# A change to a kernel

A Trainium2 kernel in Tile for eight cores. Each change is traced through the code before it is run; then its result is given, and at the end why.

## The inputs

From the reference program:

~~~python
kernel_name = 'mk_seq_postln_d1_jaxref_r8_7a7bdb'
~~~

The reference program's inputs, by name, type and shape, before any split over the cores:

~~~text
L0_attn_x: bfloat16 [4, 1024, 128]
L0_attn_time_decay: bfloat16 [128]
L0_attn_time_first: bfloat16 [128]
L0_attn_time_mix_k: bfloat16 [1, 1, 128]
L0_attn_time_mix_v: bfloat16 [1, 1, 128]
L0_attn_time_mix_r: bfloat16 [1, 1, 128]
L0_attn_W_key: bfloat16 [128, 128]
L0_attn_W_value: bfloat16 [128, 128]
L0_attn_W_receptance: bfloat16 [128, 128]
L0_attn_W_output: bfloat16 [128, 128]
L0_ffn_centroids: bfloat16 [8, 128]
L0_ffn_routing_bias: bfloat16 [8]
L0_ffn_Wfc_r: bfloat16 [8, 512, 128]
L0_ffn_Wproj_r: bfloat16 [8, 128, 512]
L0_ffn_Wfc_sh: bfloat16 [2, 512, 128]
L0_ffn_Wproj_sh: bfloat16 [2, 128, 512]
~~~

## The kernel

This version passes the check below. Parts that the changes do not touch are left out, as marked.

~~~python
import numpy as np
import concourse.bass as bass
import concourse.tile as tile
from concourse import mybir
BF = mybir.dt.bfloat16
F32 = mybir.dt.float32
I32 = mybir.dt.int32
U32 = mybir.dt.uint32
ALU = mybir.AluOpType
ACT = mybir.ActivationFunctionType
ENG = mybir.EngineType
ALL8 = ("core_a", "core_b", "hbm")
GROUPS = [list(range(8))]
T = 512
NG = 4
C = 128
NC = T // C
RCLAMP = 40.0
def input_shard_spec():
    return {
        "L0_attn_x": (("core_a", "core_b"), None, None),
        "L0_ffn_Wfc_r": (ALL8, None, None),
        "L0_ffn_Wproj_r": (ALL8, None, None),
        "L0_ffn_Wfc_sh": (None, ALL8, None),
        "L0_ffn_Wproj_sh": (None, None, ALL8),
    }
def kernel(tc, ins, outs):
    nc = tc.nc
    V, S, P_, G = nc.vector, nc.scalar, nc.tensor, nc.gpsimd
    out = outs[0]
    x = ins["L0_attn_x"]
    def vec(n):
        t = ins["L0_attn_" + n]
        v = t[0, 0, :] if len(t.shape) == 3 else t[:]
        return v.rearrange("(p o) -> p o", o=1)
    with (
        tc.sbuf_pool(name="const", bufs=1) as cp,
        tc.sbuf_pool(name="work", bufs=1) as wp,
        tc.sbuf_pool(name="hbuf", bufs=6) as hb_pool,
        tc.psum_pool(name="pup", bufs=3) as pu,
        tc.psum_pool(name="pone", bufs=5) as po,
        tc.manual_schedule(engines={ENG.PE, ENG.DVE, ENG.Activation, ENG.Pool, ENG.SP}),
    ):
        def const(shape, dt, name):
            return cp.tile(shape, dt, name=name)
        def one(shape, dt, name):
            return po.tile(shape, dt, name=name, tag="one")
        def upt(shape, dt, name):
            return pu.tile(shape, dt, name=name, tag="up")
        x0 = const([128, NG, 128], BF, "x0")
        x1h = const([128, NG, 128], BF, "x1h")
        wraw = const([128, 4, 128], BF, "wraw")
        vecs = {n: const([128, 1], BF, n) for n in ("time_decay", "time_first", "time_mix_k", "time_mix_v", "time_mix_r")}
        pidt = const([128, 1], U32, "pidt")
        fraw = const([128, 5, 128], BF, "fraw")
        praw = const([128, 5, 128], BF, "praw")
        craw = const([8, 128], BF, "craw")
        biasb = const([128, 8], BF, "biasb")
# ... lines 59 to 67 left out
        def load_vec(eng, n):
            eng.dma_start(out=vecs[n][:], in_=vec(n))
        def load_w(i, n):
            nc.sync.dma_start(out=wraw[:, i, :], in_=ins["L0_attn_W_" + n][:, :])
        S.dma_start(out=pidt[:], in_=nc.partition_id_tensor[:, :].partition_broadcast(128))
        S.dma_start(out=x1h[:], in_=x[0, T : 2 * T, :].rearrange("(p g) c -> p g c", g=NG))
# ... lines 74 to 84 left out
        def eye(t):
            G.memset(t[:], 0.0)
            G.affine_select(
                out=t[:], in_=t[:], compare_op=ALU.not_equal, fill=1.0, base=0, pattern=[[-1, 128]], channel_multiplier=1
            )
# ... lines 90 to 118 left out
        def warm(n):
            for _ in range(n):
                P_.matmul(spin[:], dz[:, 0:128], dz[:], start=True, stop=True)
        warm(4)
        pe, dve, act, pool = "pe", "dve", "act", "pool"
        ops, order_in = {}, []
        def op(key, eng, dur, fn, deps=(), due=None, ring=None, uses=(), at=0.0):
            ops[key] = dict(eng=eng, dur=dur, fn=fn, deps=list(deps), due=due, ring=ring, uses=uses, at=at)
            order_in.append(key)
# ... lines 128 to 139 left out
        wcol = const([128, 1], F32, "wcol")
        rampw = const([128, T], F32, "rampw")
        uw = const([128, 1], F32, "uw")
        rlim = const([128, 1], F32, "rlim")
        zn = wp.tile([128, T], F32, name="zn")
        noend = const([128, 1], F32, "noend")
        eb = const([128, 1], F32, "eb")
        O = wp.tile([128, T + 1], F32, name="O")
        ez = wp.tile([128, T], F32, name="ez")
        zj = wp.tile([128, T], F32, name="zj")
# ... lines 150 to 154 left out
        d = wp.tile([128, T], F32, name="d")
        dpos = wp.tile([128, T], F32, name="dpos")
        dneg = wp.tile([128, T], F32, name="dneg")
        dlim = wp.tile([128, T], F32, name="dlim")
        A2 = wp.tile([128, T], F32, name="A2")
        B2 = wp.tile([128, T], BF, name="B2")
        R = wp.tile([128, T], BF, name="R")
        Q = wp.tile([128, T + 1], F32, name="Q")
        P = wp.tile([128, T + 1], F32, name="P")
        vs = wp.tile([128, T], BF, name="vs")
        tr = wp.tile([128, T], F32, name="tr")
        Bv = wp.tile([128, T], BF, name="Bv")
        num = wp.tile([128, T], F32, name="num")
        den = wp.tile([128, T], F32, name="den")
        lnd = wp.tile([128, T], F32, name="lnd")
        rec = wp.tile([128, T], F32, name="rec")
        rw = wp.tile([128, T], BF, name="rw")
        r0 = wp.tile([128, C], F32, name="r0")
        sr0 = wp.tile([128, C], F32, name="sr0")
        ps = {}
        def cols(c):
            return slice(c * C, (c + 1) * C), slice(c * C + 1, (c + 1) * C + 1), slice(c * C, c * C + 1)
        def scan_q(c):
            s, s1, c0 = cols(c)
            V.tensor_tensor_scan(Q[:, s1], A2[:, s], B2[:, s], Q[:, c0], op0=ALU.mult, op1=ALU.add)
        def scan_p(c):
            s, s1, c0 = cols(c)
            V.tensor_tensor_scan(P[:, s1], A2[:, s], Bv[:, s], P[:, c0], op0=ALU.mult, op1=ALU.add)
        def wkv_den(c, eng):
            s = cols(c)[0]
            eng.tensor_add(den[:, s], R[:, s], Q[:, s])
        def wkv_num(c, eng):
            s = cols(c)[0]
            eng.tensor_add(num[:, s], num[:, s], P[:, s])
        def wkv_rec(c):
            s = cols(c)[0]
            V.reciprocal(rec[:, s], den[:, s])
        def wkv_bv(c, eng):
            s = cols(c)[0]
            eng.tensor_mul(Bv[:, s], B2[:, s], vs[:, s])
        def wkv_rv(c, eng):
            s = cols(c)[0]
            eng.tensor_mul(num[:, s], R[:, s], vs[:, s])
        def wkv3(c):
            s = slice(c * C, (c + 1) * C)
            V.tensor_mul(rw[:, s], num[:, s], rec[:, s])
        biasf = const([128, 8], F32, "biasf")
        cc2 = const([128, 2, 8], BF, "cc2")
        wc2 = const([128, 2, 8], BF, "wc2")
        def split(dst, src, scale):
            V.tensor_scalar(dst[:, 0, :], src, scale, None, op0=ALU.mult)
            V.scalar_tensor_tensor(dst[:, 1, :], src, scale, dst[:, 0, :], op0=ALU.mult, op1=ALU.subtract)
        live = {}
        def cent1():
            live["cent"] = one([128, 2, 8], F32, "cent")
            P_.matmul(live["cent"][:, 0, :], center[:], centT[:], start=True, stop=True)
        def cent2():
            split(cc2, live["cent"][:, 0, :], 1.0)
        def cent3():
            for h in range(2):
                P_.matmul(live["cent"][:, 1, :], wraw[:, 3, :], cc2[:, h, :], start=(h == 0), stop=(h == 1))
        def cent4():
            split(wc2, live["cent"][:, 1, :], 0.5)
        gath = const([128, NC, 8, 128], BF, "gath")
        x1 = [const([128, 128], F32, f"x1_{c}") for c in range(NC)]
        x1T = [const([128, 128], BF, f"x1T_{c}") for c in range(NC)]
        acc = [const([128, 128], F32, f"acc_{c}") for c in range(NC)]
        cws = [const([128, 8], F32, f"cw_{c}") for c in range(NC)]
        outt = [const([128, 128], BF, f"outt_{c}") for c in range(NC)]
        def ln_mv(tag):
            return const([128, 2], F32, "mv" + tag)
        def ln_stats(src, mv, tag):
            st = const([128, 6], F32, "st" + tag)
            V.bn_stats(st[:], src)
            V.bn_aggr(mv[:], st[:])
        def ln_rstd(mv, tag, act):
            rs = cp.tile([128, 2], F32, name="rs" + tag)
            if act:
                S.activation(rs[:, 0:1], mv[:, 1:2], ACT.Ln, bias=epsb[:])
                S.activation(rs[:, 1:2], rs[:, 0:1], ACT.Exp, scale=-0.5)
            else:
                V.tensor_scalar(rs[:, 0:1], mv[:, 1:2], 1e-5, None, op0=ALU.add)
                G.tensor_tensor(rs[:, 1:2], rs[:, 0:1], mhalf[:], op=ALU.pow)
            return rs
        def ln_norm(dst, src, mv, rs, eng=V):
            eng.tensor_scalar(dst, src, mv[:, 0:1], rs[:, 1:2], op0=ALU.subtract, op1=ALU.mult)
        def pre_a(c):
            pre = one([128, 136], F32, f"pre{c}")
            zp = pre[:, 0:128]
            P_.matmul(zp, xoT[:, 1 + c * C : 1 + (c + 1) * C], ident[:], start=True, stop=False)
            P_.matmul(zp, rw[:, c * C : (c + 1) * C], wo[:], start=False, stop=True)
            live["pre", c] = pre
            route_a(c)
        def bn1(c):
            live["st", c] = const([128, 6], F32, f"sta{c}")
            V.bn_stats(live["st", c][:], live["pre", c][:, 0:128])
        def bn2(c):
            live["mv", c] = const([128, 2], F32, f"mva{c}")
            V.bn_aggr(live["mv", c][:], live["st", c][:])
        def bn3(c):
            live["rs", c] = const([128, 2], F32, f"rsa{c}")
            V.tensor_scalar(live["rs", c][:, 0:1], live["mv", c][:, 1:2], 1e-5, None, op0=ALU.add)
        def bn4(c):
            rs = live["rs", c]
            G.tensor_tensor(rs[:, 1:2], rs[:, 0:1], mhalf[:], op=ALU.pow)
        def pre_c(c):
            ln_norm(x1[c][:], live["pre", c][:, 0:128], live["mv", c], live["rs", c])
        def pre_d(c):
            live["xtp", c] = one([128, 128], F32, f"xtp{c}")
            P_.transpose(live["xtp", c][:], x1[c][:], identf[:])
        def pre_e(c, e):
            (S.copy if e == act else V.tensor_copy)(x1T[c][:], live["xtp", c][:])
        def route_a(c):
            rp = live["pre", c][:, 128:136]
            cs = slice(c * C, (c + 1) * C)
            for h in range(2):
                P_.matmul(rp, xoT[:, 1 + c * C : 1 + (c + 1) * C], cc2[:, h, :], start=(h == 0), stop=False)
            for h in range(2):
                P_.matmul(rp, rw[:, cs], wc2[:, h, :], start=False, stop=(h == 1))
        def route_b(c):
            bal = const([128, 8], F32, f"bal{c}")
            V.scalar_tensor_tensor(
                bal[:], live["pre", c][:, 128:136], live["rs", c][:, 1:2], biasf[:], op0=ALU.mult, op1=ALU.add
            )
            live["bal", c] = bal
        def route_max(c):
            m8 = const([128, 8], F32, f"m8{c}")
            V.max(m8[:], live["bal", c][:])
            live["m8", c] = m8
        def route_sel(c):
            sel = const([128, 8], F32, f"sel{c}")
            V.tensor_scalar(sel[:], live.pop(("bal", c))[:], live.pop(("m8", c))[:, 1:2], 0.5, op0=ALU.is_ge, op1=ALU.mult)
            live["sel", c] = sel
        def route_th(c):
            th = const([128, 8], F32, f"th{c}")
            S.activation(th[:], live["pre", c][:, 128:136], ACT.Tanh, scale=live["rs", c][:, 1:2])
            live["th", c] = th
        def route_sum(c):
            th, sel = live["th", c], live["sel", c]
            sth = const([128, 8], F32, f"sth{c}")
            ts = const([128, 1], F32, f"ts{c}")
            V.tensor_tensor_reduce(
                out=sth[:], in0=sel[:], in1=th[:], scale=-0.5, scalar=0.0, op0=ALU.mult, op1=ALU.add, accum_out=ts[:]
            )
            live["route", c] = (th, sel, ts)
        def route_c(c):
            th, sel, ts = live["route", c]
            t2 = const([128, 8], F32, f"t2{c}")
            S.activation(t2[:], th[:], ACT.Tanh, scale=0.5, bias=ts[:])
            live["t2", c] = t2
        def route_d(c):
            th, sel, ts = live.pop(("route", c))
            V.scalar_tensor_tensor(cws[c][:], live.pop(("t2", c))[:], 1.0, sel[:], op0=ALU.add, op1=ALU.mult)
        units = [(c, u) for c in range(NC) for u in (range(10) if c < NC - 1 else (2, 3, 4, 5, 6, 7, 8, 9, 0, 1))]
        def up(i):
            c, u = units[i]
            ps = upt([128, 4, C], F32, "up")
            for q in range(4):
                w = wsh[:, u * 4 + q, 0, :] if u < 2 else wrf[:, u - 2, q, :]
                P_.matmul(ps[:, q, :], w, x1T[c][:], start=True, stop=True)
            live["ps", i] = ps
        def gelu(i):
            hb = hb_pool.tile([128, 4, C], BF, name="hb", tag="hb")
            S.activation(hb[:], live.pop(("ps", i))[:], ACT.Gelu)
            live["hb", i] = hb
        def accinit(c):
            V.scalar_tensor_tensor(acc[c][:], x1[c][:], 2.0, live["accp"][:], op0=ALU.mult, op1=ALU.add)
        def groups(c):
            return [(e, 1) for e in range(8)] if c == NC - 1 else [(0, 4), (4, 4)]
        def down(i):
            c, u = units[i]
            hb = live.pop(("hb", i))
            if u < 2:
                if u == 0:
                    live["accp"] = one([128, 128], F32, f"accp{c}")
                accp = live["accp"]
                for q in range(4):
                    P_.matmul(accp[:], hb[:, q, :], wsh[:, u * 4 + q, 1, :], start=(u == 0 and q == 0), stop=(u == 1 and q == 3))
                return
            e = u - 2
            for e0, n in groups(c):
                if e0 <= e < e0 + n:
                    break
            if e == e0:
                live["pd"] = one([128, n, 128], F32, "pd")
            pd = live["pd"]
            for q in range(4):
                P_.matmul(pd[:, e - e0, :], hb[:, q, :], wrp[:, e, q, :], start=(q == 0), stop=(q == 3))
            if e != e0 + n - 1:
                return
            live["pd", c, e0] = pd
        def combine1(c, e):
            V.scalar_tensor_tensor(
                acc[c][:], live.pop(("pd", c, e))[:, 0, :], cws[c][:, e : e + 1], acc[c][:], op0=ALU.mult, op1=ALU.add
            )
        def comb1(c, e0):
            prod = const([128, 4, 128], F32, f"prod{c}_{e0}")
            V.tensor_tensor(
                prod[:], live["pd", c, e0][:], cws[c][:, e0 : e0 + 4].unsqueeze(2).to_broadcast([128, 4, 128]), op=ALU.mult
            )
            live["prod", c, e0] = prod
        def comb2(c, e0, eng):
            prod = live["prod", c, e0]
            eng.tensor_add(prod[:, 0:2, :], prod[:, 0:2, :], prod[:, 2:4, :])
        def comb3(c, e0, eng):
            prod = live["prod", c, e0]
            eng.tensor_add(prod[:, 0, :], prod[:, 0, :], prod[:, 1, :])
        def comb4(c, e0, eng):
            eng.tensor_add(acc[c][:], acc[c][:], live["prod", c, e0][:, 0, :])
        def fin1(c):
            live["stb", c] = const([128, 6], F32, f"stb{c}")
            V.bn_stats(live["stb", c][:], acc[c][:])
        def fin2(c):
            live["mvb", c] = const([128, 2], F32, f"mvb{c}")
            V.bn_aggr(live["mvb", c][:], live["stb", c][:])
        def fin3(c):
            live["rsb", c] = const([128, 2], F32, f"rsb{c}")
            V.tensor_scalar(live["rsb", c][:, 0:1], live["mvb", c][:, 1:2], 1e-5, None, op0=ALU.add)
        def fin4(c):
            rs = live["rsb", c]
            G.tensor_tensor(rs[:, 1:2], rs[:, 0:1], mhalf[:], op=ALU.pow)
        def rstd1(key, mvkey, c):
            live[key, c] = const([128, 2], F32, f"{key}{c}")
            S.activation(live[key, c][:, 0:1], live[mvkey, c][:, 1:2], ACT.Ln, bias=epsb[:])
        def rstd2(key, c):
            S.activation(live[key, c][:, 1:2], live[key, c][:, 0:1], ACT.Exp, scale=-0.5)
        def fin5(c, eng):
            ln_norm(outt[c][:], acc[c][:], live["mvb", c], live["rsb", c], eng)
        def fin6(c):
            with tc.collective(replica_groups=GROUPS, shared_outs=[gath[:, c]], sems=1) as cc:
                (rs_,) = cc.sems
                inc = cc.remote_dma_broadcast_einops(gath[:, c], outt[c][:], remote_sem=rs_, repeat="R p f -> S p R f")
                cc.wait_inc(rs_, inc, acquire=[gath[:, c]])
            o4 = out[:, :, :].rearrange("b (s c p) d -> c p (b s) d", p=C, s=2)
            nc.sync.dma_start(out=o4[c], in_=gath[:, c])
        def on(engines):
            return V if engines == dve else S
        def copy_on(dst, src):
            def run(e):
                (V.tensor_copy if e == dve else S.copy)(dst, src())
            return run
        def mul_on(dst, src, scale):
            def run(e):
                if e == dve:
                    V.tensor_scalar(dst, src(), scale, None, op0=ALU.mult)
                else:
                    S.activation(dst, src(), ACT.Copy, scale=scale)
            return run
        def mul_on2(dst, src, scale):
            def run(e):
                if e == act:
                    S.activation(dst, src, ACT.Identity, scale=scale)
                else:
                    V.tensor_scalar(dst, src, scale, None, op0=ALU.mult)
            return run
        def vg(e):
            return V if e == dve else G
        dp = (dve, pool)
        def untok(dst, name):
            S.copy(dst[:, 1:].rearrange("c (p g) -> c p g", g=NG), ps[name][:].rearrange("c (g p) -> c p g", g=NG))
        def tpx_():
            ps["tpx"] = upt([128, T], BF, "tpx")
            for g in range(NG):
                P_.transpose(ps["tpx"][:, g * 128 : (g + 1) * 128], x0[:, g, :], ident[:])
        def txo_():
            t = ps["txo"] = upt([128, T], F32, "txo")
            for g in range(NG):
                P_.matmul(t[:, g * 128 : (g + 1) * 128], x0[:, g, :], i0[:], start=True, stop=False)
                P_.matmul(t[:, g * 128 : (g + 1) * 128], x1h[:, g, :], i1[:], start=False, stop=True)
        def wtrans(i, n):
            ps["tp" + n] = one([128, 128], BF, "tpw" + n)
            P_.transpose(ps["tp" + n][:], wraw[:, i, :], ident[:])
        def proj(n, w, src):
            ps[n] = one([128, T], F32, n)
            P_.matmul(ps[n][:], w1[w][:], src[:, 1 : T + 1], start=True, stop=False)
            P_.matmul(ps[n][:], w2[w][:], src[:, 0:T], start=False, stop=True)
        def mix(n, eng, h):
            if h == 0:
                eng.tensor_copy(mixf[n][:, 0:1], vecs["time_mix_" + n][:])
            else:
                eng.tensor_scalar(mixf[n][:, 1:2], vecs["time_mix_" + n][:], -1.0, 1.0, op0=ALU.mult, op1=ALU.add)
        def tpw5(name, raw):
            ps[name] = upt([128, 5, 128], BF, name)
            for i in range(5):
                P_.transpose(ps[name][:, i, :], raw[:, (i + 4) % 5, :], ident[:])
# ... lines 440 to 454 left out
        TS = lambda out, in0, s1, s2=None, op0=ALU.mult, op1=None: (
# ... lines 456 to 463 left out
        op("i0", dve, 0.26, lambda: V.scalar_tensor_tensor(
            i0[:], ident[:], f[:], ident[:], op0=ALU.mult, op1=ALU.subtract, reverse1=True), ["f"])
        op("xpT", act, 0.48, lambda: untok(xpT, "tpx"), ["tpx"], uses=[("tpx",)])
        op("txo", pe, 0.86, txo_, ["i0", "i1"], ring=("up", ("txo",)), uses=[("txo",)], at=12.2)
        op("xoT0", dve, 0.13, lambda: TS(xoT[:, 0:1], xpT[:, T : T + 1], f[:]), ["xpT", "f"])
        op("xoT", act, 0.48, lambda: untok(xoT, "txo"), ["txo", "xoT0"], uses=[("txo",)])
        op("tpk", pe, 0.11, lambda: wtrans(0, "k"), ring=("one", ("tpk",)), uses=[("tpk",)], at=11.55)
        op("wcol0", act, 0.09, lambda: S.activation(wcol[:], vecs["time_decay"][:], ACT.Exp), at=12.3)
        op("wcol", dve, 0.07, lambda: TS(wcol[:], wcol[:], -1.0), ["wcol0"])
        for h in range(2):
            op(("mixk", h), dve, 0.07, lambda h=h: mix("k", V, h), at=11.7)
            op(("wk", h), dve, 0.19, lambda h=h: TS((w1, w2)[h]["k"][:], ps["tpk"][:], mixf["k"][:, h : h + 1]),
               [("mixk", h), "tpk"], uses=[("tpk",)])
        op("nf", dve, 0.07, lambda: TS(nf[:], f[:], -1.0), ["f"])
        op("ob", dve, 0.07, lambda: TS(ob[:], f[:], -1.0, 1e38, op0=ALU.add, op1=ALU.mult), ["f"])
        op("rampw", either, (0.61, 0.4), mul_on2(rampw[:], ramp[:], wcol[:]), ["wcol"])
        op("kp", pe, 0.85, lambda: proj("kp", "k", xpT), [("wk", 0), ("wk", 1), "xpT"], ring=("one", ("kp",)), uses=[("kp",)])
        op("k", pe, 0.43, lambda: proj("k", "k", xoT), [("wk", 0), ("wk", 1), "xoT"], ring=("one", ("k",)), uses=[("k",)])
        op("tpv", pe, 0.06, lambda: wtrans(1, "v"), ring=("one", ("tpv",)), uses=[("tpv",)], at=12.7)
        op("tpr", pe, 0.06, lambda: wtrans(2, "r"), ring=("one", ("tpr",)), uses=[("tpr",)], at=13.4)
        op("uw", dve, 0.07, lambda: V.tensor_add(uw[:], vecs["time_first"][:], wcol[:]), ["wcol"], at=13.8)
        op("rlim", dve, 0.07, lambda: TS(rlim[:], uw[:], -1.0, RCLAMP, op0=ALU.mult, op1=ALU.add), ["uw"])
        for h in range(2):
            op(("mixv", h), dp, (0.07, 0.15), lambda e, h=h: mix("v", vg(e), h), at=13.0)
            op(("wv", h), either, 0.25, lambda e, h=h: mul_on((w1, w2)[h]["v"][:], lambda: ps["tpv"][:], mixf["v"][:, h : h + 1])(e),
               [("mixv", h), "tpv"], uses=[("tpv",)])
            op(("mixr", h), dp, (0.07, 0.15), lambda e, h=h: mix("r", vg(e), h), at=14.65)
            op(("wr", h), dp, (0.1, 0.57), lambda e, h=h: vg(e).tensor_scalar((w1, w2)[h]["r"][:], wrT[:], mixf["r"][:, h : h + 1], None, op0=ALU.mult),
               [("mixr", h), "wrT"])
        op("wrT", either, 0.18, copy_on(wrT[:], lambda: ps["tpr"][:]), ["tpr"], uses=[("tpr",)])
        op("v", pe, 0.43, lambda: proj("v", "v", xoT), [("wv", 0), ("wv", 1), "xoT"], ring=("one", ("v",)), uses=[("v",)])
        op("vp", pe, 0.43, lambda: proj("vp", "v", xpT), [("wv", 0), ("wv", 1), "xpT"], ring=("one", ("vp",)), uses=[("vp",)])
        op("r", pe, 0.43, lambda: proj("r", "r", xoT), [("wr", 0), ("wr", 1), "xoT"], ring=("one", ("r",)), uses=[("r",)])
        op("zn", dve, 0.62, lambda: V.tensor_tensor_reduce(
            out=zn[:], in0=ps["kp"][:], in1=rampw[:], scale=-1.0, scalar=3e38, op0=ALU.add, op1=ALU.min, accum_out=noend[:]),
            ["kp", "rampw"], uses=[("kp",)])
        op("O0", dve, 0.13, lambda: TS(O[:, 0:1], noend[:], nf[:], ob[:], op0=ALU.mult, op1=ALU.add), ["zn", "nf", "ob"])
        op("eb", dve, 0.07, lambda: V.tensor_add(eb[:], noend[:], ob[:]), ["zn", "ob"])
        op("ez", act, 0.7, lambda: S.activation(ez[:], zn[:], ACT.Exp, scale=-1.0, bias=eb[:], accum_out=Q[:, 0:1]), ["eb"])
        op("zj", dve, 0.62, lambda: V.scalar_tensor_tensor(
            zj[:], ez[:], 1.0, ps["vp"][:], op0=ALU.mult, op1=ALU.mult, accum_out=P[:, 0:1]), ["ez", "vp"], uses=[("vp",)])
        op("tpf", pe, 0.28, lambda: tpw5("tpf", fraw), ring=("up", ("tpf",)), uses=[("tpf",)], at=13.2)
        op("tpq", pe, 0.28, lambda: tpw5("tpq", praw), ring=("up", ("tpq",)), uses=[("tpq",)], at=14.3)
        op(("wm", 0), either, 0.18, copy_on(wmine[:, 0, :], lambda: ps["tpf"][:, 0, :]), ["tpf"], uses=[("tpf",)])
        op(("wm", 1), either, 0.18, copy_on(wmine[:, 1, :], lambda: ps["tpq"][:, 0, :]), ["tpq"], uses=[("tpq",)])
        def words(dst, src):
            def run(e):
                if e == dve:
                    V.tensor_copy(dst().rearrange("p k f -> p (k f)").bitcast(I32), src().rearrange("p k f -> p (k f)").bitcast(I32))
                else:
                    S.copy(dst(), src())
            return run
        op(("wm", 2), either, (0.48, 0.4), words(lambda: wmine[:, 2:6, :], lambda: ps["tpf"][:, 1:5, :]), ["tpf"], uses=[("tpf",)])
        op(("wm", 3), either, (0.48, 0.4), words(lambda: wmine[:, 6:10, :], lambda: ps["tpq"][:, 1:5, :]), ["tpq"], uses=[("tpq",)])
        op(("send", 0), pool, 0.6, lambda: send(0), [("wm", 0), ("wm", 1)], due=16.3)
        op(("send", 1), pool, 0.6, lambda: send(1), [("wm", 2), ("send", 0)], due=18)
        op(("send", 2), pool, 0.6, lambda: send(2), [("wm", 3), ("send", 1)], due=19.5)
        for h, lo, hi, z in (("A", 0, C, 1.0), ("B", C, T, 2.0)):
            s = slice(lo, hi)
            big = h == "B"
            op("O" + h, dve, 0.91 if big else 0.38, lambda lo=lo, hi=hi: V.tensor_tensor_scan(
                O[:, lo + 1 : hi + 1], wcol[:].to_broadcast([128, hi - lo]), ps["k"][:, lo:hi], O[:, lo : lo + 1],
                op0=ALU.add, op1=ALU.max), ["k", "OA" if big else "O0"], uses=[("k",)])
            op("d" + h, dve, 0.53 if big else 0.26, lambda s=s: V.scalar_tensor_tensor(
                d[:, s], O[:, s], wcol[:], ps["k"][:, s], op0=ALU.add, op1=ALU.subtract, reverse1=True), ["O" + h], uses=[("k",)])
            op("dneg" + h, dve, 0.27 if big else 0.14, lambda s=s: TS(dneg[:, s], d[:, s], 0.0, op0=ALU.min), ["d" + h])
            op("dpos" + h, dve, 0.27 if big else 0.14, lambda s=s: TS(dpos[:, s], d[:, s], 0.0, op0=ALU.max), ["d" + h])
            op("dlim" + h, dve, 0.33 if big else 0.2, lambda s=s: TS(dlim[:, s], d[:, s], rlim[:], op0=ALU.min), ["d" + h, "rlim"])
            op("B2" + h, act, 0.41 if big else 0.2, lambda s=s: S.activation(B2[:, s], dneg[:, s], ACT.Exp), ["dneg" + h])
            op("A2" + h, act, 0.41 if big else 0.2, lambda s=s: S.activation(A2[:, s], dpos[:, s], ACT.Exp, scale=-1.0), ["dpos" + h])
            op("R" + h, act, 0.51 if big else 0.29, lambda s=s: S.activation(R[:, s], dlim[:, s], ACT.Exp, bias=uw[:]), ["dlim" + h, "uw"])
            op("vs" + h, either, 0.4 if big else 0.18, copy_on(vs[:, s], lambda s=s: ps["v"][:, s]), ["v"], uses=[("v",)])
        op(("bv", 0), dp, (0.14, 0.38), lambda e: wkv_bv(0, vg(e)), ["B2A", "vsA"])
        op(("rv", 0), dp, (0.2, 0.38), lambda e: wkv_rv(0, vg(e)), ["RA", "vsA"])
        op(("q", 0), dve, 0.38, lambda: scan_q(0), ["A2A", "B2A", "ez"])
        op(("p", 0), dve, 0.38, lambda: scan_p(0), ["A2A", ("bv", 0), "zj"])
        op(("den", 0), dp, (0.2, 0.41), lambda e: wkv_den(0, vg(e)), [("q", 0), "RA"])
        op(("num", 0), dp, (0.2, 0.41), lambda e: wkv_num(0, vg(e)), [("p", 0), ("rv", 0)])
        op("r0", dve, 0.2, lambda: TS(r0[:], ps["r"][:, sA], -41.0, op0=ALU.max), ["r"], uses=[("r",)])
        op("r1", act, 0.2, lambda: S.activation(r0[:], r0[:], ACT.Exp, scale=-1.0), ["r0"])
        op("r2", act, 0.29, lambda: S.activation(r0[:], r0[:], ACT.Ln, bias=oneb[:]), ["r1"])
        op("sr", act, 0.29, lambda: S.activation(sr0[:], r0[:], ACT.Exp, scale=-1.0, bias=ln2[:]), ["r2"])
        op(("ntr", 0), dp, (0.2, 0.41), lambda e: vg(e).tensor_mul(num[:, sA], num[:, sA], sr0[:]), [("num", 0), "sr"])
        op("lnd", act, 0.2, lambda: S.activation(lnd[:, sA], den[:, sA], ACT.Ln), [("den", 0)])
        op(("rec", 0), act, 0.2, lambda: S.activation(rec[:, sA], lnd[:, sA], ACT.Exp, scale=-1.0), ["lnd"])
        op(("rw", 0), dve, 0.2, lambda: wkv3(0), [("ntr", 0), ("rec", 0)])
        op("tpo", pe, 0.06, lambda: wtrans(3, "o"), ring=("one", ("tpo",)), uses=[("tpo",)], at=15.4)
        op("wo", either, 0.18, mul_on(wo[:], lambda: ps["tpo"][:], 0.5), ["tpo"], uses=[("tpo",)])
        def cps_():
            ps["cps"] = one([128, 8], BF, "cps")
            P_.transpose(ps["cps"][:], craw[:], ident[0:8, 0:8])
        op("cps", pe, 0.03, cps_, ring=("one", ("cps",)), uses=[("cps",)], at=15.6)
        op("centT", either, 0.08, copy_on(centT[:], lambda: ps["cps"][:]), ["cps"], uses=[("cps",)])
        op("cent1", pe, 0.03, cent1, ["centT"], ring=("one", ("cent",)), uses=[("cent",)])
        op("cent2", dve, 0.35, cent2, ["cent1"], uses=[("cent",)])
        op("cent3", pe, 0.03, cent3, ["cent2"], uses=[("cent",)], at=15.4)
        op("cent4", dve, 0.35, cent4, ["cent3"], uses=[("cent",)])
        op("biasf", dp, (0.07, 0.19), lambda e: vg(e).tensor_scalar(biasf[:], biasb[:], 0.5, None, op0=ALU.mult), at=16.3)
        op(("zp", 0), pe, 0.22, lambda: pre_a(0), [("rw", 0), "wo", "cent4"], ring=("one", ("pre", 0)), uses=[("pre", 0)])
        op(("bn1", 0), dve, 0.2, lambda: bn1(0), [("zp", 0)], uses=[("pre", 0)])
        op(("bn2", 0), dve, 0.07, lambda: bn2(0), [("bn1", 0)])
        op(("bn3", 0), act, 0.19, lambda: rstd1("rs", "mv", 0), [("bn2", 0)])
        op(("bn4", 0), act, 0.19, lambda: rstd2("rs", 0), [("bn3", 0)])
        op(("norm", 0), dve, 0.32, lambda: pre_c(0), [("bn4", 0)], uses=[("pre", 0)])
        op(("xtp", 0), pe, 0.14, lambda: pre_d(0), [("norm", 0)], ring=("one", ("xtp", 0)), uses=[("xtp", 0)])
        op(("x1T", 0), either, (0.18, 0.2), lambda e: pre_e(0, e), [("xtp", 0)], uses=[("xtp", 0)])
        op("tbl", act, 1.28, lambda: S.preload_act_table_set("gelu_and_others"),
           ["B2B", "A2B", "RB", ("bn4", 0), ("rec", 0), "sr", "ez", ("wm", 3), ("wm", 2), "vsB", "wo"])
        for n, t in ((7, 17.6), (7, 20.4), (2, 22.8)):
            for j in range(n):
                op(("warm", t, j), pe, 0.22, lambda: warm(1), at=t + j * 0.23, due=t + j * 0.23 + 0.6)
        RATE = 0.53
        TF = 23.6
        LN = NC - 1
        def tanh(lo, hi):
            S.activation(tr[:, lo:hi], ps["r"][:, lo:hi], ACT.Tanh, scale=0.5)
        op("tanh1", act, 0.2, lambda: tanh(C, 2 * C), ["tbl"], uses=[("r",)])
        op("tanh", act, 0.3, lambda: tanh(2 * C, T), ["tbl"], uses=[("r",)])
        op("tr1", dp, (0.2, 0.81), lambda e: vg(e).tensor_scalar(tr[:, 2 * C :], tr[:, 2 * C :], 1.0, None, op0=ALU.add), ["tanh"])
        for c in range(NC):
            def k_(n, c=c):
                return (n, c)
            def f_(g, *a):
                return lambda: g(*a)
            P0 = [("pre", c)]
            if c > 0:
                s = cols(c)[0]
                prev = [("q", c - 1), "A2B", "B2B"]
                prevp = [("p", c - 1)]
                op(("bv", c), dp, (0.14, 0.38), lambda e, c=c: wkv_bv(c, vg(e)), ["B2B", "vsB"])
                op(("rv", c), dp, (0.2, 0.38), lambda e, c=c: wkv_rv(c, vg(e)), ["RB", "vsB"])
                op(("q", c), dve, 0.38, f_(scan_q, c), prev)
                op(("den", c), dp, (0.2, 0.41), lambda e, c=c: wkv_den(c, vg(e)), [("q", c), "RB"])
                op(("rec", c), dve, 0.87, f_(wkv_rec, c), [("den", c)])
                op(("p", c), dve, 0.38, f_(scan_p, c), prevp + [("bv", c)])
                op(("num", c), dp, (0.2, 0.41), lambda e, c=c: wkv_num(c, vg(e)), [("p", c), ("rv", c)])
                if c == 1:
                    op(("ntr", c), dve, 0.26, lambda s=s: V.scalar_tensor_tensor(
                        num[:, s], tr[:, s], 1.0, num[:, s], op0=ALU.add, op1=ALU.mult), [("num", c), "tanh1"])
                else:
                    op(("ntr", c), dp, (0.2, 0.41), lambda e, s=s: vg(e).tensor_mul(num[:, s], num[:, s], tr[:, s]), [("num", c), "tr1"])
                op(("rw", c), dve, 0.2, f_(wkv3, c), [("ntr", c), ("rec", c)])
                op(("zp", c), pe, 0.22, f_(pre_a, c), [("rw", c), "cent4"], ring=("one", ("pre", c)), uses=P0)
                op(("bn1", c), dve, 0.2, f_(bn1, c), [("zp", c)], uses=P0)
                op(("bn2", c), dve, 0.07, f_(bn2, c), [("bn1", c)])
                op(("bn3", c), dve, 0.07, f_(bn3, c), [("bn2", c)])
                op(("bn4", c), pool, 0.51, f_(bn4, c), [("bn3", c)])
                op(("norm", c), dve, 0.32, f_(pre_c, c), [("bn4", c)], uses=P0)
                op(("xtp", c), pe, 0.14, f_(pre_d, c), [("norm", c)], ring=("one", ("xtp", c)), uses=[("xtp", c)])
                op(("x1T", c), either, (0.18, 0.2), lambda e, c=c: pre_e(c, e), [("xtp", c)], uses=[("xtp", c)])
            N = [("norm", c)]
            B4 = [("bn4", c)]
            op(("rb", c), dve, 0.14, f_(route_b, c), B4, uses=P0)
            op(("max", c), dve, 0.08, f_(route_max, c), [("rb", c)])
            op(("sel", c), dve, 0.13, f_(route_sel, c), [("max", c)])
            op(("th", c), act, 0.15, f_(route_th, c), [("rb", c), "tbl"], uses=P0)
            op(("sum", c), dve, 0.1, f_(route_sum, c), [("sel", c), ("th", c)])
            op(("t2", c), act, 0.19, f_(route_c, c), [("sum", c)])
            op(("cw", c), dve, 0.08, f_(route_d, c), [("t2", c)])
            t0 = TF + c * 10 * RATE
            if c < LN:
                op(("ai", c), dve, 0.2, f_(accinit, c), N + [("down", c * 10 + 1)], uses=[("accp", c)], due=t0 + 6 * RATE)
                for g, e0 in enumerate((0, 4)):
                    last = ("down", c * 10 + 5 + e0)
                    lag = t0 + (5 + e0 + 4) * RATE
                    prior = ("c4", c, 0) if g else ("ai", c)
                    op(("c1", c, e0), dve, 0.6, f_(comb1, c, e0), [last, ("cw", c)], uses=[("pd", c, e0)], due=lag - 0.8)
                    op(("c2", c, e0), dp, (0.33, 0.68), lambda e, c=c, e0=e0: comb2(c, e0, vg(e)), [("c1", c, e0)], due=lag)
                    op(("c3", c, e0), dp, (0.2, 0.41), lambda e, c=c, e0=e0: comb3(c, e0, vg(e)), [("c2", c, e0)], due=lag + 0.8)
                    op(("c4", c, e0), dp, (0.2, 0.41), lambda e, c=c, e0=e0: comb4(c, e0, vg(e)), [("c3", c, e0), prior], due=lag + 1.3)
                fd = t0 + 16 * RATE
                op(("f1", c), dve, 0.2, f_(fin1, c), [("c4", c, 4)])
                op(("f2", c), dve, 0.07, f_(fin2, c), [("f1", c)])
                op(("f3", c), dve, 0.07, f_(fin3, c), [("f2", c)])
# ... lines 638 to 640 left out
            else:
                op("a0", dp, (0.14, 0.49), lambda e, c=c: vg(e).tensor_scalar(acc[c][:], x1[c][:], 2.0, None, op0=ALU.mult), N)
                for e in range(8):
                    op(("k1", e), dve, 0.26, f_(combine1, c, e), [("down", c * 10 + e), ("cw", c)] + ([("k1", e - 1)] if e else ["a0"]),
                       uses=[("pd", c, e)], due=t0 + (e + 3) * RATE)
        for i, (c, u) in enumerate(units):
            X = [("x1T", c)]
            op(("up", i), pe, 0.265, f_(up, i), X, ring=("up", ("ups", i)), uses=[("ups", i)])
            op(("gelu", i), act, 0.48, f_(gelu, i), [("up", i), ("gelu", i - 1) if i else "tbl"], uses=[("ups", i)], due=TF + i * RATE)
            ring, tile = None, ("accp", c) if u < 2 else None
            if u == 0:
                ring = ("one", tile)
            if u >= 2:
                e = u - 2
                e0 = e if c == LN else e // 4 * 4
                tile = ("pd", c, e0)
                if e == e0:
                    ring = ("one", tile)
            op(("down", i), pe, 0.265, f_(down, i), [("gelu", i)] + ([("down", i - 1)] if i else []), ring=ring, uses=[tile], due=TF + 0.9 + i * RATE)
        succ = {k_: [] for k_ in ops}
        for k_, o in ops.items():
            for d_ in o["deps"]:
                succ[d_].append(k_)
        late = {}
        def dur(o, e_):
            if isinstance(o["eng"], tuple):
                return o["dur"][o["eng"].index(e_)] if isinstance(o["dur"], tuple) else o["dur"]
            return o["dur"]
        def same(a_, b_):
            return ops[a_]["eng"] == ops[b_]["eng"]
        def latest(k_):
            if k_ not in late:
                o = ops[k_]
                t = [o["due"]] if o["due"] is not None else []
                for n in succ[k_]:
                    t.append(latest(n) - (0.13 if same(n, k_) else 0.2) - dur(o, o["eng"][0] if isinstance(o["eng"], tuple) else o["eng"]))
                late[k_] = min(t) if t else 99.0
            return late[k_]
        users = {}
        for k_, o in ops.items():
            for t_ in o["uses"]:
                users.setdefault(t_, []).append(k_)
        rings = {"one": [None] * 5, "up": [None] * 2}
        free = {pe: 11.0, act: 11.55, dve: 9.3, pool: 14.4}
        end, ran, todo = {}, {}, list(order_in)
        def slot_of(o):
            best = None
            for j, held in enumerate(rings[o["ring"][0]]):
                hold = users[held] if held else []
                if any(h not in end for h in hold):
                    continue
                t = max([end[h] + 0.2 for h in hold], default=0.0)
                if best is None or t < best[0]:
                    best = (t, j)
            return best
        while todo:
            best = None
            ready = {pe: [], act: [], dve: [], pool: []}
            for k_ in todo:
                o = ops[k_]
                if any(d_ not in end for d_ in o["deps"]):
                    continue
                hold = 0.0
                if o["ring"]:
                    sl = slot_of(o)
                    if sl is None:
                        continue
                    hold = sl[0]
                for e_ in (o["eng"] if isinstance(o["eng"], tuple) else (o["eng"],)):
                    t = max(free[e_], o["at"], hold)
                    for d_ in o["deps"]:
                        t = max(t, end[d_] + (0.13 if ran[d_] == e_ else 0.2))
                    ready[e_].append((t, k_))
            for e_, cand in ready.items():
                if not cand:
                    continue
                t0 = min(cand, key=lambda p_: p_[0])[0]
                cand = [p_ for p_ in cand if not (e_ == dve and ops[p_[1]]["eng"] == dp and p_[0] > 24.0)] or cand
                t0 = min(cand, key=lambda p_: p_[0])[0]
                t, k_ = min((p_ for p_ in cand if p_[0] <= t0 + 0.03), key=lambda p_: latest(p_[1]))
                if best is None or t < best[0]:
                    best = (t, e_, k_)
            t, e_, k_ = best
            o = ops[k_]
            if o["ring"]:
                rings[o["ring"][0]][slot_of(o)[1]] = o["ring"][1]
                if k_ == ("up", 0):
                    rings["up"].append(None)
            free[e_] = end[k_] = t + dur(o, e_)
            ran[k_] = e_
            todo.remove(k_)
            if isinstance(o["eng"], tuple):
                o["fn"](e_)
            else:
                o["fn"]()
        S.preload_act_table_set("natural_log_exp_and_others")
        V.tensor_add(acc[LN][:], acc[LN][:], live["accp"][:])
        fin1(LN)
        fin2(LN)
        rstd1("rsb", "mvb", LN)
        rstd2("rsb", LN)
        fin5(LN, V)
        fin6(LN)
~~~

## The check

Each version is built for the chip and then run in the instruction-level simulator with its race detector on. The run must end, and the outputs must be finite and agree with the reference within bounds. A version can fail by a data race, a semaphore race, a deadlock, NaN or inf, wrong values, a read of memory that it has not written, or a refusal by the build. The simulator fills memory that was never written with NaN and refuses most reads of bytes that still belong to an earlier tile. Tile gives a tile its slot at its first write; tiles of one tag take their slots in the order in which the code first writes them, while other ready work may be reordered; a deadlock over slots is found when the kernel is built. The race detector takes semaphore waits and drains, with what follows from them, as order. Queue order serves between TensorE's matmuls and transposes, except in the row-tile case below; on another engine it does not order a compute instruction's write after an earlier compute instruction's read, whatever the distance. It also counts as data races, when nothing orders them, two engines on one PSUM bank and 32-partition quadrant, reads included; two matmuls from different row tiles of one tiling mode into one bank and quadrant; and two Pool instructions in which different Q7 cores both read or both write the same 16 partitions, the cores being counted from each operand's start partition. A wait on an engine's compute instruction covers its earlier compute instructions. Most reads of SBUF or PSUM bytes last written under another tensor's name are refused, padding included.

## Change 1, to the kernel above

~~~diff
--- before.py
+++ after.py
@@ -16,6 +16,31 @@
 C = 128
 NC = T // C
 RCLAMP = 40.0
+ORDER = [
+    2, 30, 26, 0, 6, 3, 5, 11, 10, 4, 17, 13, 14, 15, 7, 12, 19, 16, 20, 8, 9, 18, 38, 23, 34, 24, 39, 32, 33,
+    25, 21, 52, 22, 31, 27, 44, 46, 43, 36, 45, 40, 41, 86, 35, 28, 29, 37, 53, 49, 61, 47, 50, 54, 57, 87, 88,
+    56, 60, 55, 58, 59, 102, 104, 70, 69, 103, 42, 76, 105, 106, 107, 71, 108, 72, 74, 77, 78, 79, 81, 73, 89,
+    84, 62, 90, 91, 64, 109, 75, 85, 82, 48, 80, 83, 93, 51, 67, 63, 66, 182, 110, 112, 65, 111, 94, 95, 68,
+    183, 113, 145, 114, 146, 115, 143, 148, 96, 97, 101, 118, 98, 99, 144, 149, 116, 117, 184, 222, 185, 121,
+    124, 100, 254, 147, 122, 150, 151, 257, 260, 255, 256, 258, 261, 263, 123, 125, 187, 188, 152, 221, 264,
+    153, 154, 155, 186, 156, 119, 157, 226, 269, 266, 267, 270, 259, 262, 128, 272, 273, 265, 223, 275, 276,
+    268, 278, 158, 271, 274, 120, 189, 281, 190, 126, 127, 129, 159, 284, 191, 227, 192, 193, 277, 160, 279,
+    282, 287, 280, 290, 285, 293, 288, 291, 224, 283, 286, 194, 161, 162, 195, 225, 130, 196, 296, 133, 299,
+    289, 294, 163, 292, 297, 302, 92, 197, 305, 199, 295, 300, 303, 306, 198, 228, 308, 229, 164, 134, 311, 200,
+    165, 166, 230, 231, 298, 131, 132, 232, 233, 201, 167, 314, 301, 304, 168, 169, 307, 202, 309, 203, 312,
+    317, 315, 318, 234, 238, 239, 135, 136, 235, 137, 320, 321, 170, 310, 323, 313, 172, 324, 173, 240, 245,
+    326, 316, 174, 138, 329, 139, 327, 241, 242, 319, 206, 171, 140, 141, 142, 330, 332, 335, 322, 325, 328,
+    236, 338, 333, 331, 341, 334, 204, 336, 339, 237, 344, 342, 243, 347, 345, 348, 337, 175, 350, 340, 351,
+    176, 177, 353, 178, 179, 180, 181, 205, 207, 208, 209, 343, 211, 212, 356, 346, 213, 359, 354, 357, 360,
+    349, 352, 362, 244, 246, 365, 355, 358, 210, 247, 248, 249, 368, 250, 214, 215, 363, 366, 361, 251, 216,
+    369, 371, 372, 374, 217, 218, 219, 220, 364, 367, 370, 373, 252, 253, 375, 376, 377, 378, 379, 380, 381, 1,
+]
+ENGINES = (
+    "-pp-------------a-------a--pp----aa-a--a----pp----a---a--a-----pa------p--p------------pa-ap------p-"
+    "------p---p-d-------pp---pp--d---------------p-d---------------------------pp-----a--p-------------d"
+    "-------p----------p-------ad---d-------pp--------d-----------pp----p-----d-p--d--------p-p----------"
+    "------d-------d--------p---dd--p--p------------d-----p------------p---------------"
+)
 def input_shard_spec():
     return {
         "L0_attn_x": (("core_a", "core_b"), None, None),
@@ -36,7 +61,7 @@
     with (
         tc.sbuf_pool(name="const", bufs=1) as cp,
         tc.sbuf_pool(name="work", bufs=1) as wp,
-        tc.sbuf_pool(name="hbuf", bufs=6) as hb_pool,
+        tc.sbuf_pool(name="hbuf", bufs=12) as hb_pool,
         tc.psum_pool(name="pup", bufs=3) as pu,
         tc.psum_pool(name="pone", bufs=5) as po,
         tc.manual_schedule(engines={ENG.PE, ENG.DVE, ENG.Activation, ENG.Pool, ENG.SP}),
@@ -479,15 +504,15 @@
         op("rampw", either, (0.61, 0.4), mul_on2(rampw[:], ramp[:], wcol[:]), ["wcol"])
         op("kp", pe, 0.85, lambda: proj("kp", "k", xpT), [("wk", 0), ("wk", 1), "xpT"], ring=("one", ("kp",)), uses=[("kp",)])
         op("k", pe, 0.43, lambda: proj("k", "k", xoT), [("wk", 0), ("wk", 1), "xoT"], ring=("one", ("k",)), uses=[("k",)])
-        op("tpv", pe, 0.06, lambda: wtrans(1, "v"), ring=("one", ("tpv",)), uses=[("tpv",)], at=12.7)
-        op("tpr", pe, 0.06, lambda: wtrans(2, "r"), ring=("one", ("tpr",)), uses=[("tpr",)], at=13.4)
-        op("uw", dve, 0.07, lambda: V.tensor_add(uw[:], vecs["time_first"][:], wcol[:]), ["wcol"], at=13.8)
+        op("tpv", pe, 0.06, lambda: wtrans(1, "v"), ring=("one", ("tpv",)), uses=[("tpv",)], at=13.2)
+        op("tpr", pe, 0.06, lambda: wtrans(2, "r"), ring=("one", ("tpr",)), uses=[("tpr",)], at=14.2)
+        op("uw", dve, 0.07, lambda: V.tensor_add(uw[:], vecs["time_first"][:], wcol[:]), ["wcol"], at=14.25)
         op("rlim", dve, 0.07, lambda: TS(rlim[:], uw[:], -1.0, RCLAMP, op0=ALU.mult, op1=ALU.add), ["uw"])
         for h in range(2):
-            op(("mixv", h), dp, (0.07, 0.15), lambda e, h=h: mix("v", vg(e), h), at=13.0)
+            op(("mixv", h), dp, (0.07, 0.15), lambda e, h=h: mix("v", vg(e), h), at=13.45)
             op(("wv", h), either, 0.25, lambda e, h=h: mul_on((w1, w2)[h]["v"][:], lambda: ps["tpv"][:], mixf["v"][:, h : h + 1])(e),
                [("mixv", h), "tpv"], uses=[("tpv",)])
-            op(("mixr", h), dp, (0.07, 0.15), lambda e, h=h: mix("r", vg(e), h), at=14.65)
+            op(("mixr", h), dp, (0.07, 0.15), lambda e, h=h: mix("r", vg(e), h), at=14.45)
             op(("wr", h), dp, (0.1, 0.57), lambda e, h=h: vg(e).tensor_scalar((w1, w2)[h]["r"][:], wrT[:], mixf["r"][:, h : h + 1], None, op0=ALU.mult),
                [("mixr", h), "wrT"])
         op("wrT", either, 0.18, copy_on(wrT[:], lambda: ps["tpr"][:]), ["tpr"], uses=[("tpr",)])
@@ -502,8 +527,8 @@
         op("ez", act, 0.7, lambda: S.activation(ez[:], zn[:], ACT.Exp, scale=-1.0, bias=eb[:], accum_out=Q[:, 0:1]), ["eb"])
         op("zj", dve, 0.62, lambda: V.scalar_tensor_tensor(
             zj[:], ez[:], 1.0, ps["vp"][:], op0=ALU.mult, op1=ALU.mult, accum_out=P[:, 0:1]), ["ez", "vp"], uses=[("vp",)])
-        op("tpf", pe, 0.28, lambda: tpw5("tpf", fraw), ring=("up", ("tpf",)), uses=[("tpf",)], at=13.2)
-        op("tpq", pe, 0.28, lambda: tpw5("tpq", praw), ring=("up", ("tpq",)), uses=[("tpq",)], at=14.3)
+        op("tpf", pe, 0.28, lambda: tpw5("tpf", fraw), ring=("up", ("tpf",)), uses=[("tpf",)], at=13.4)
+        op("tpq", pe, 0.28, lambda: tpw5("tpq", praw), ring=("up", ("tpq",)), uses=[("tpq",)], at=14.0)
         op(("wm", 0), either, 0.18, copy_on(wmine[:, 0, :], lambda: ps["tpf"][:, 0, :]), ["tpf"], uses=[("tpf",)])
         op(("wm", 1), either, 0.18, copy_on(wmine[:, 1, :], lambda: ps["tpq"][:, 0, :]), ["tpq"], uses=[("tpq",)])
         def words(dst, src):
@@ -547,7 +572,7 @@
         op("lnd", act, 0.2, lambda: S.activation(lnd[:, sA], den[:, sA], ACT.Ln), [("den", 0)])
         op(("rec", 0), act, 0.2, lambda: S.activation(rec[:, sA], lnd[:, sA], ACT.Exp, scale=-1.0), ["lnd"])
         op(("rw", 0), dve, 0.2, lambda: wkv3(0), [("ntr", 0), ("rec", 0)])
-        op("tpo", pe, 0.06, lambda: wtrans(3, "o"), ring=("one", ("tpo",)), uses=[("tpo",)], at=15.4)
+        op("tpo", pe, 0.06, lambda: wtrans(3, "o"), ring=("one", ("tpo",)), uses=[("tpo",)], at=14.95)
         op("wo", either, 0.18, mul_on(wo[:], lambda: ps["tpo"][:], 0.5), ["tpo"], uses=[("tpo",)])
         def cps_():
             ps["cps"] = one([128, 8], BF, "cps")
@@ -556,7 +581,7 @@
         op("centT", either, 0.08, copy_on(centT[:], lambda: ps["cps"][:]), ["cps"], uses=[("cps",)])
         op("cent1", pe, 0.03, cent1, ["centT"], ring=("one", ("cent",)), uses=[("cent",)])
         op("cent2", dve, 0.35, cent2, ["cent1"], uses=[("cent",)])
-        op("cent3", pe, 0.03, cent3, ["cent2"], uses=[("cent",)], at=15.4)
+        op("cent3", pe, 0.03, cent3, ["cent2"], uses=[("cent",)], at=0.0)
         op("cent4", dve, 0.35, cent4, ["cent3"], uses=[("cent",)])
         op("biasf", dp, (0.07, 0.19), lambda e: vg(e).tensor_scalar(biasf[:], biasb[:], 0.5, None, op0=ALU.mult), at=16.3)
         op(("zp", 0), pe, 0.22, lambda: pre_a(0), [("rw", 0), "wo", "cent4"], ring=("one", ("pre", 0)), uses=[("pre", 0)])
@@ -657,87 +682,17 @@
                 if e == e0:
                     ring = ("one", tile)
             op(("down", i), pe, 0.265, f_(down, i), [("gelu", i)] + ([("down", i - 1)] if i else []), ring=ring, uses=[tile], due=TF + 0.9 + i * RATE)
-        succ = {k_: [] for k_ in ops}
-        for k_, o in ops.items():
-            for d_ in o["deps"]:
-                succ[d_].append(k_)
-        late = {}
-        def dur(o, e_):
+        op("tbl2", act, 1.28, lambda: S.preload_act_table_set("natural_log_exp_and_others"), [("gelu", 39)])
+        op("last", dve, 0.2, lambda: V.tensor_add(acc[LN][:], acc[LN][:], live["accp"][:]), [("down", 39), ("k1", 7)], uses=[("accp", LN)])
+        op(("f1", LN), dve, 0.2, lambda: fin1(LN), ["last"])
+        op(("f2", LN), dve, 0.07, lambda: fin2(LN), [("f1", LN)])
+        op(("f3", LN), act, 0.19, lambda: rstd1("rsb", "mvb", LN), [("f2", LN), "tbl2"])
+        op(("f4", LN), act, 0.09, lambda: rstd2("rsb", LN), [("f3", LN)])
+        op(("f5", LN), dve, 0.26, lambda: fin5(LN, V), [("f4", LN)])
+        op(("f6", LN), pool, 0.6, lambda: fin6(LN), [("f5", LN)])
+        for j, e_ in zip(ORDER, ENGINES):
+            o = ops[order_in[j]]
             if isinstance(o["eng"], tuple):
-                return o["dur"][o["eng"].index(e_)] if isinstance(o["dur"], tuple) else o["dur"]
-            return o["dur"]
-        def same(a_, b_):
-            return ops[a_]["eng"] == ops[b_]["eng"]
-        def latest(k_):
-            if k_ not in late:
-                o = ops[k_]
-                t = [o["due"]] if o["due"] is not None else []
-                for n in succ[k_]:
-                    t.append(latest(n) - (0.13 if same(n, k_) else 0.2) - dur(o, o["eng"][0] if isinstance(o["eng"], tuple) else o["eng"]))
-                late[k_] = min(t) if t else 99.0
-            return late[k_]
-        users = {}
-        for k_, o in ops.items():
-            for t_ in o["uses"]:
-                users.setdefault(t_, []).append(k_)
-        rings = {"one": [None] * 5, "up": [None] * 2}
-        free = {pe: 11.0, act: 11.55, dve: 9.3, pool: 14.4}
-        end, ran, todo = {}, {}, list(order_in)
-        def slot_of(o):
-            best = None
-            for j, held in enumerate(rings[o["ring"][0]]):
-                hold = users[held] if held else []
-                if any(h not in end for h in hold):
-                    continue
-                t = max([end[h] + 0.2 for h in hold], default=0.0)
-                if best is None or t < best[0]:
-                    best = (t, j)
-            return best
-        while todo:
-            best = None
-            ready = {pe: [], act: [], dve: [], pool: []}
-            for k_ in todo:
-                o = ops[k_]
-                if any(d_ not in end for d_ in o["deps"]):
-                    continue
-                hold = 0.0
-                if o["ring"]:
-                    sl = slot_of(o)
-                    if sl is None:
-                        continue
-                    hold = sl[0]
-                for e_ in (o["eng"] if isinstance(o["eng"], tuple) else (o["eng"],)):
-                    t = max(free[e_], o["at"], hold)
-                    for d_ in o["deps"]:
-                        t = max(t, end[d_] + (0.13 if ran[d_] == e_ else 0.2))
-                    ready[e_].append((t, k_))
-            for e_, cand in ready.items():
-                if not cand:
-                    continue
-                t0 = min(cand, key=lambda p_: p_[0])[0]
-                cand = [p_ for p_ in cand if not (e_ == dve and ops[p_[1]]["eng"] == dp and p_[0] > 24.0)] or cand
-                t0 = min(cand, key=lambda p_: p_[0])[0]
-                t, k_ = min((p_ for p_ in cand if p_[0] <= t0 + 0.03), key=lambda p_: latest(p_[1]))
-                if best is None or t < best[0]:
-                    best = (t, e_, k_)
-            t, e_, k_ = best
-            o = ops[k_]
-            if o["ring"]:
-                rings[o["ring"][0]][slot_of(o)[1]] = o["ring"][1]
-                if k_ == ("up", 0):
-                    rings["up"].append(None)
-            free[e_] = end[k_] = t + dur(o, e_)
-            ran[k_] = e_
-            todo.remove(k_)
-            if isinstance(o["eng"], tuple):
-                o["fn"](e_)
+                o["fn"]({"a": act, "d": dve, "p": pool}[e_])
             else:
                 o["fn"]()
-        S.preload_act_table_set("natural_log_exp_and_others")
-        V.tensor_add(acc[LN][:], acc[LN][:], live["accp"][:])
-        fin1(LN)
-        fin2(LN)
-        rstd1("rsb", "mvb", LN)
-        rstd2("rsb", LN)
-        fin5(LN, V)
-        fin6(LN)
~~~

### Trace

1. The hunks, in order.
   - New `ORDER` (382 op numbers) and `ENGINES` (one letter each).
   - `hbuf` goes from 6 to 12 slots of [128,4,128] BF, 1 KiB per partition each.
   - `at=` changes on `tpv`, `tpr`, `uw`, `mixv`, `mixr`, `tpf`, `tpq`, `tpo`, `cent3`.
   - The list scheduler (`succ`, `latest`, `slot_of`, `free`, `rings`) goes away. Eight tail ops `tbl2` to `("f6", LN)` are added, and a replay loop calls `ops[order_in[j]]["fn"]`.

2. The replay ignores deps. `for j, e_ in zip(ORDER, ENGINES)` reads only `eng` and `fn`, so `deps`, `at`, `due`, `ring` and `uses` no longer have any effect. Tile draws dependencies from code order: a read emitted before its write does not wait for that write. The list itself must therefore place every writer before its readers.

3. Numbering of the ops. The top entry is 381, and the last eight ops are 374 (`tbl2`) to 381 (`f6`). The 40 units fill 254 to 373: `up` i = 254+3i, `gelu` 255+3i, `down` 256+3i.
   - c=3 has 17+7+9 = 33 ops, 221 to 253.
   - c=2 and c=1 have 24+1+8+3 printed, plus lines partly left out. Three ops there (f4, f5, f6) give 39 each: 182 to 220 and 143 to 181. c=0 has 22: 121 to 142.
   - Below that: `tr1` 120, `tanh` 119, `tanh1` 118, warms 102 to 117, `tbl` 101, `x1T0` 100, `xtp0` 99, `norm0` 98, `bn4` 97, `bn1` 94, `zp0` 93, `biasf` 92, `cent4` 91, `cent1` 88, `centT` 87, `cps` 86, `wo` 85, `tpo` 84, `rw0` 83.
   - Further down, `OA` to `vsB` are 52 to 69, `tpf` 43, `tpq` 44, `r` 37, `kp` 20, `i0` 5. Ops 0 to 4 are left out.

4. Is that numbering right? `ORDER` has `83, 93`, after 85 and 91: `zp0` after `rw0`, `wo`, `cent4`. It has `96, 97, 101, 118, 98, 99`, then `100, 254`: Ln, Exp, table, tanh, norm, transpose, x1T, first up. The letters agree: position 16 is `a` for 19 (`rampw`), position 24 is `a` for 34 (`wrT`), positions 27 and 28 are `pp` for 32 and 33. The numbering holds.

5. The `up` tag, 3 slots. First trips: 0 (presumably `tpx`, its only reader 6 following), 7, 44, 43; all their copies (6, 9, 46, 48, 45, 47) come before 254. Then 254, 257, 260 come, and 255, 258, 261 release them before 263. Middle: 278, 281, 284 live, then 279 and 282 before 287 and 290. Late: 353, 356, 359 live, then 354, 357, 360 before 362. Never a fourth of these, so likely no slot cycle.

6. The `one` tag, 5 slots. At 37 the live tiles are k, vp, cps, v, r: five. Next comes 87, which ends cps, and then 88 opens cent: five again. 69 ends v and 42 ends vp before 84 opens tpo. Middle: at 274, pre1, pd(0,0), xtp1, pd(0,4) are four. At 304, pre2, pd(1,0), pre3, pd(1,4) are four. Last chunk: at 358, the single-expert tiles of 349, 352, 355, 358 are four, since 246 already ran. The count never passes five.

7. `hb`, 12 slots: `gelu` 366 (i=37) needs `down` 25 (331) earlier, and 331 is far ahead. The growth is 6 KiB; the total cannot be formed from what is printed.

8. Tail: 372, 374, then 373, 252, 253, 375 to 381. `last` (375) follows 373 and 253; `f3` (378) follows `tbl2`. `f6` is 381. These lines call what the old tail called.

9. Does each reader follow its writer elsewhere? 129 (`c1`) follows 127 (`cw0`) and 271 (`down5`); 128 follows 98 and 259 (`down1`); 125 follows 123 and 124; 73 follows 70 and 42; 101 follows 41, 66, 67, 68, 79, 82, 96, 97, so no Exp falls after the table switch. These hold. Op 1 stands last; what it writes is left out, and nothing is rested on it.

10. `biasf`, op 92. Its only printed write is `vg(e).tensor_scalar(biasf[:], biasb[:], 0.5, ...)`. Its reader is `route_b`: `V.scalar_tensor_tensor(bal[:], ..., biasf[:], op0=ALU.mult, op1=ALU.add)`. The op is `op(("rb", c), dve, 0.14, f_(route_b, c), B4, uses=P0)`, with `B4 = [("bn4", c)]`, so `biasf` was never a listed dep. Before, `at=16.3` let the list scheduler place it early by time; nothing does so now.

11. Where does 92 stand? Counting `ORDER` by lines: 29, 27, 25, 25, 22, 21, 21, 21, 21 entries, 212 before the line `289, 294, 163, 292, 297, 302, 92`. So 92 is position 218, and its letter is the `p` at offset 18 of the third `ENGINES` line: Pool. `rb` for c=0 is 121, the last entry of the fifth line, position 127. `rb` for c=1 is 160, position 189. `rb` for c=2 is 199, after 218.

12. So `route_b(0)` and `route_b(1)` are emitted before any write of `biasf`. Could another write come earlier? `const([128, 8], F32, "biasf")` only declares it, and `biasb` is a different BF tile. No other printed line writes it, and `const` has bufs=1 with its own name, so no earlier tile of that name supplies bytes. Tile would order the Pool write after these reads as write-after-read, not before them. The read at position 127 thus takes bytes that nothing has written, on every schedule.

13. Consequence downstream, were the read allowed: never-written bytes are NaN, which would enter `bal`, then `V.max`, `is_ge`, `sel` and the combine weights of chunks 0 and 1. The primary event is the unwritten read.

14. Weighing. Slot rings, table order and tail hold up. The certain fault is the `biasf` read by ops 121 and 160 ahead of op 92. It should be reported first as a read of memory never written; a NaN report is the nearest alternative, a build refusal for a tile without a slot the next.

Verdict before the run: it reads memory that it has not written, or goes out of bounds (chance of passing: 4 in 100).

### Result

The version read memory that it had not written, or went out of bounds.

~~~text
concourse.bass_interp.WorkerFailure: Worker process crashed during simulation: 2 (exit code 1), 3 (exit code 1), 4 (exit code 1), 5 (exit code 1), 6 (exit code 1), 7 (exit code 1), 8 (exit code 1)
Worker 2 raised RuntimeError: Attempt to read data for sbuf tensor biasf_231 (id: 82) accessed memory that's uninitialized
(The other workers' errors are in this exception's `raised`, and on stderr.)
~~~

## Trying a fix

Steps 10 to 12 found this fault. `biasf_231` in worker 2's message is the [128, 8] F32 tile that op 92 writes at position 218, after `route_b` reads it in ops 121 and 160. A repair needs 92 and its Pool letter ahead of 121.

~~~diff
--- before.py
+++ after.py
@@ -22,10 +22,10 @@
     56, 60, 55, 58, 59, 102, 104, 70, 69, 103, 42, 76, 105, 106, 107, 71, 108, 72, 74, 77, 78, 79, 81, 73, 89,
     84, 62, 90, 91, 64, 109, 75, 85, 82, 48, 80, 83, 93, 51, 67, 63, 66, 182, 110, 112, 65, 111, 94, 95, 68,
-    183, 113, 145, 114, 146, 115, 143, 148, 96, 97, 101, 118, 98, 99, 144, 149, 116, 117, 184, 222, 185, 121,
+    183, 113, 145, 114, 146, 115, 143, 148, 96, 97, 101, 118, 98, 99, 92, 144, 149, 116, 117, 184, 222, 185, 121,
     124, 100, 254, 147, 122, 150, 151, 257, 260, 255, 256, 258, 261, 263, 123, 125, 187, 188, 152, 221, 264,
     153, 154, 155, 186, 156, 119, 157, 226, 269, 266, 267, 270, 259, 262, 128, 272, 273, 265, 223, 275, 276,
     268, 278, 158, 271, 274, 120, 189, 281, 190, 126, 127, 129, 159, 284, 191, 227, 192, 193, 277, 160, 279,
     282, 287, 280, 290, 285, 293, 288, 291, 224, 283, 286, 194, 161, 162, 195, 225, 130, 196, 296, 133, 299,
-    289, 294, 163, 292, 297, 302, 92, 197, 305, 199, 295, 300, 303, 306, 198, 228, 308, 229, 164, 134, 311, 200,
+    289, 294, 163, 292, 297, 302, 197, 305, 199, 295, 300, 303, 306, 198, 228, 308, 229, 164, 134, 311, 200,
     165, 166, 230, 231, 298, 131, 132, 232, 233, 201, 167, 314, 301, 304, 168, 169, 307, 202, 309, 203, 312,
     317, 315, 318, 234, 238, 239, 135, 136, 235, 137, 320, 321, 170, 310, 323, 313, 172, 324, 173, 240, 245,
@@ -38,6 +38,6 @@
 ENGINES = (
     "-pp-------------a-------a--pp----aa-a--a----pp----a---a--a-----pa------p--p------------pa-ap------p-"
-    "------p---p-d-------pp---pp--d---------------p-d---------------------------pp-----a--p-------------d"
-    "-------p----------p-------ad---d-------pp--------d-----------pp----p-----d-p--d--------p-p----------"
+    "------p---p-d-------ppp---pp--d---------------p-d---------------------------pp-----a--p-------------d"
+    "-------p-----------------ad---d-------pp--------d-----------pp----p-----d-p--d--------p-p----------"
     "------d-------d--------p---dd--p--p------------d-----p------------p---------------"
 )
~~~

Op 92 now precedes all four `route_b` calls, so each read of `biasf` waits for the Pool write. Its `p` moves too: one is added before the letters of ops 144 and 149, and one is taken from the old place, so both lists keep their length. The chief risks are a miscounted letter, which would pick a wrong engine or raise a KeyError, and op 1, still last, whose output is not printed. The printed deps checked elsewhere hold. Chance of passing: 88 in 100.

The patched version passed the check.

The run confirms that writing `biasf` before op 121 removes the fault; nothing was run on a chip. The patch cures it: the four `route_b` reads now follow the write. The replay stays, and both lists keep their length. It gives up only the late place of op 92, whose Pool work now comes ahead of op 144. Any earlier place before 121, its letter moved along, would order it too, provided that the load of `biasb`, which is in left-out lines, still precedes it. Op 1 remains unread in print.

## Why change 1 failed

The deciding rule: a write must be emitted before its readers, because Tile can only make a later write wait for reads that precede it. Under the replay, the emission list alone settles that order.

Before the change the entry in the op's `deps` was missing as well. The removed list scheduler placed `biasf` by its time model, with `at=16.3` as the earliest start, and that timing kept the write ahead of the reads in emission order.

A chip would be harmed: chunks 0 and 1 would take leftover SBUF bytes as the routing bias. The size of that error was not run.

The trace in hindsight. Steps 10 to 12 decided it, and their positions recount correctly, as does the Pool letter at offset 18 of the third `ENGINES` line. The passing run of the patched version bears them out.

Step 9's "no Exp falls after the table switch" is too wide: op 379 (`rstd2` of the tail) is an Exp emitted after op 101, though behind the `tbl2` load at op 374. Step 13's path of NaN through `is_ge`, `sel` and the combine weights is unsupported: `is_ge` outputs a comparison, and no run shown settles how it treats NaN.

Step 3 took three left-out ops for each of chunks 0, 1 and 2; its 22 ops for chunk 0 include three that are not printed. Step 5's "presumably `tpx`" also rests on left-out lines. Step 4's engine letters support the numbering, and so does the pass after op 92 was moved by number. That steps 5 and 6 find no slot cycle agrees with both runs, which got past the build. What op 1 writes, standing last, stays unprinted; the patched version passed with it there.

To carry over. When a dependency-driven scheduler is replaced by a frozen emission list, check for every tile that its writer's position precedes each reader's, above all where the old dependency list omitted that edge and timing alone kept it in order.
